# A change to a kernel

A Trainium2 kernel in raw Bass. Each change is traced through the code before it is run; then its result is given, and at the end why.

## The inputs

From the reference program:

~~~python
kernel_name = 'mk_hybrid_d1_jaxref_r8_5093e1'
~~~

The reference program's inputs, by name, type and shape:

~~~text
L0_attn_a_x: float32 [8, 256, 128]
L0_attn_a_Win: float32 [128, 512]
L0_attn_a_bin: float32 [512]
L0_attn_a_Wx: float32 [256, 40]
L0_attn_a_bx: float32 [40]
L0_attn_a_Wdt: float32 [8, 256]
L0_attn_a_bdt: float32 [256]
L0_attn_a_A_log: float32 [256, 16]
L0_attn_a_Dp: float32 [256]
L0_attn_a_Wout: float32 [256, 128]
L0_attn_a_bout: float32 [128]
L0_attn_b_ternary_factor_u: float32 [1024, 128]
L0_attn_b_ternary_factor_v: float32 [1024, 128]
L0_ffn_Wp1: float32 [128, 128]
L0_ffn_bp1: float32 [128]
L0_ffn_Wp2: float32 [128, 8]
L0_ffn_bp2: float32 [8]
L0_ffn_W1: float32 [8, 128, 256]
L0_ffn_b1: float32 [8, 256]
L0_ffn_W2: float32 [8, 256, 128]
L0_ffn_b2: float32 [8, 128]
L0_ffn_Wo: float32 [128, 128]
L0_ffn_bo: float32 [128]
~~~

## The kernel

This version passes the check below. Parts that the changes do not touch are left out, as marked.

~~~python
from contextlib import ExitStack
import concourse.bass as bass
# ... lines 3 to 8 stand in the diff
ACT = mybir.ActivationFunctionType
AX = mybir.AxisListType.X
P = 128
E_CONST = 2.718281828459045
LOG1P_SPLIT = 2.0 ** -7
def wait(eng, sem, value):
    if not isinstance(value, int) or value > 0:
        eng.wait_ge(sem, value)
class Chain:
    def __init__(self, eng, sem, base):
        self.eng, self.sem, self.count = eng, sem, base
    def __call__(self, instruction):
        self.count = self.count + 1
        instruction.then_inc(self.sem, 1)
        self.eng.wait_ge(self.sem, self.count)
def build(nc, x_in, Win, bin_, Wx, bx, Wdt, bdt, A_log, Dp, Wout, bout, Uf, Vf,
          Wp1, bp1, Wp2, bp2, W1, b1, W2, b2, Wo, bo, out):
    B, S, D = x_in.shape
    DI, NS = A_log.shape
    RK = Wdt.shape[0]
    KD = DI // P
    HB = B // 2
    HT = HB * S
    NBK = HT // 512
    CR = Uf.shape[0]
    NP = CR // P
    R = 64
    E, _, FH = W1.shape
    SB = S // P
    SCALE = 0.03125
    NIN = 2 * DI // P
    NBC = 2 * NS
    PARTS = 3 * NBC
# ... lines 42 to 46 left out
    with ExitStack() as ctx:
        def sb(name, shape, dt=F32):
            return ctx.enter_context(nc.sbuf_tensor(name, shape, dt))
        def sem(name):
            return ctx.enter_context(nc.semaphore(name))
        ps = ctx.enter_context(nc.psum_tensor("ps", [P, 8 * 512], F32))
        def bank(i, n=512, at=0):
            return ps[:, 512 * i + at:512 * i + at + n]
        x = sb("x", [P, B * S])
        hT = sb("hT", [P, B * S])
# ... lines 57 to 59 left out
        sel32 = sb("sel32", [PARTS, NBC], BF16)
        sel = sb("sel", [PARTS, NBC, P], BF16)
# ... lines 62 to 64 left out
        eps = sb("eps", [P, 2 * HB])
# ... lines 66 to 68 left out
        b12all = sb("b12all", [P, E, 3])
        win = sb("win", [P, 2 * DI])
        wx = sb("wx", [P, KD, PARTS + RK])
# ... lines 72 to 105 stand in the diff
        rstd = sb("rstd", [P, 2 * HB])
        g1 = sb("g1", [P, HB])
        rt = sb("rt", [1, 6, HB, E])
        rs = sb("rs", [1, 6, HB])
        idx = sb("idx", [1, 2 * B], U32)
        w1s = sb("w1s", [P, 2, FH])
        w2s = sb("w2s", [P, 2, 2, P])
# ... lines 113 to 129 stand in the diff
            sem("ln_tp"), sem("ln_hT"))
        rt_r1, rt_g, rt_r2, rt_d, rt_pow, rt_idx, rt_chain = (
            sem("rt_r1"), sem("rt_g"), sem("rt_r2"), sem("rt_d"), sem("rt_pow"), sem("rt_idx"),
            sem("rt_chain"))
        m_inp, m_silu, m_xp, m_bcf, m_parts, m_chain, m_dt, m_abs, m_e, m_ln, m_rel, m_u, m_y = (
            sem("m_inp"), sem("m_silu"), sem("m_xp"), sem("m_bcf"), sem("m_parts"), sem("m_chain"),
            sem("m_dt"), sem("m_abs"), sem("m_e"), sem("m_ln"), sem("m_rel"), sem("m_u"), sem("m_y"))
# ... lines 137 to 142 left out
        s_hC = [[sem(f"s_hC{r}{k}") for k in range(2)] for r in range(2)]
        s_sum = [[sem(f"s_sum{r}{k}") for k in range(2)] for r in range(2)]
        w1_ld = [sem(f"w1_ld{s}") for s in range(2)]
# ... lines 146 to 152 stand in the diff
        a_tau = [[sem(f"a_tau{r}{i}") for i in range(2)] for r in range(2)]
        a_qh = [[sem(f"a_qh{r}{i}") for i in range(2)] for r in range(2)]
# ... lines 155 to 160 stand in the diff
        st_out = sem("st_out")
        xv = x[:].rearrange("p (b k d) -> p b k d", b=B, k=SB)
        x_dram = x_in.rearrange("b (k p) d -> p b k d", p=P)
        out_dram = out.rearrange("b (k p) d -> p b k d", p=P)
        hTv = hT[:].rearrange("p (b s) -> p b s", s=S)
        LN_A0, LN_A1, LN_F1, LN_AT = 0, 2, 4, 8
        FIN_A, FIN_F1, FIN_AT, FIN_F2 = 0, 2, 6, 14
# ... lines 168 to 170 left out
        def runtime(v):
            return not isinstance(v, int)
        def at(v, scale, n):
            return bass.ds(v * scale, n) if runtime(v) else slice(v * scale, v * scale + n)
# ... lines 175 to 179 left out
        def cnt(eng, b, p):
            c = p // 2 + 1
            return snapped[eng.engine][c] if runtime(b) else 4 * b + c
        @block.sync
        def _(sp):
            for g in range(2):
                sp.dma_start(xv[:, g * HB:(g + 1) * HB], x_dram[:, g * HB:(g + 1) * HB]).then_inc(ld_x[g], 16)
                if g == 0:
                    sp.dma_start(win[:], Win).then_inc(ld_mamba, 16)
            wx_v = Wx.rearrange("(k p) n -> p k n", p=P)
            for i in range(3):
                sp.dma_start(wx[:, :, i * NBC:(i + 1) * NBC], wx_v[:, :, RK:]).then_inc(ld_mamba, 16)
            sp.dma_start(wx[:, :, PARTS:], wx_v[:, :, 0:RK]).then_inc(ld_mamba, 16)
            sp.dma_start(wdt[PARTS:PARTS + RK, :], Wdt).then_inc(ld_mamba, 16)
            sp.dma_start(wout[:], Wout.rearrange("(k p) n -> p k n", p=P)).then_inc(ld_late, 16)
            sp.dma_start(wp1[:], Wp1).then_inc(ld_late, 16)
# ... lines 196 to 203 stand in the diff
                for s in range(2):
                    wait(sp, rt_idx, (RT_A + 2 if runtime(i) or i >= 2 else RT_A + 1) if f == 0 else RT_AT + 2 * i + s + 1)
                    chosen.append(sp.value_load(idx[0:1, at(2 * i + (f * B + s), 1, 1)], min_val=0, max_val=E - 1))
                for s in range(2):
                    e = chosen[s]
                    wait(sp, f_h, 2 * j - 1 + s)
                    sp.dma_start(w1s[:, s, :], W1[bass.ds(e, 1), :, :].rearrange("a p n -> p (a n)")).then_inc(w1_ld[s], 16)
                    sp.dma_start(b12s[:, at(2 * i + s, 1, 1), :], b12all[:, bass.ds(e, 1), :]).then_inc(w1_ld[s], 16)
                for s in range(2):
                    wait(sp, f_r, 2 * j - 1 + s)
                    sp.dma_start(w2s[:, s, :, :], W2[bass.ds(chosen[s], 1), :, :].rearrange("a (c p) n -> p (a c) n", p=P))\
                        .then_inc(w2_ld[s], 16)
            sp.wait_ge(k_b12c, 1)
# ... lines 217 to 220 left out
            with sp.Fori(1, 4) as i:
                load_expert(1, i)
                sp.wait_ge(fin_x, FIN_F2 + i)
                sp.dma_start(out_dram[:, bass.ds(2 * i - 2, 2)], xv[:, bass.ds(2 * i - 2, 2)]).then_inc(st_out, 16)
            sp.wait_ge(fin_x, FIN_F2 + 4)
            sp.dma_start(out_dram[:, B - 2:B], xv[:, B - 2:B]).then_inc(st_out, 16)
            sp.wait_ge(st_out, 16 * 4)
        @block.gpsimd
        def _(pool):
            k = Chain(pool, k_pool, 0)
            k(pool.memset(ident[:], 0.0))
            k(pool.affine_select(out=ident[:], in_=ident[:], compare_op=ALU.not_equal, fill=1.0, base=0,
                                 pattern=[[-1, P]], channel_multiplier=1))
            k(pool.memset(sel32[:], 0.0))
# ... lines 235 to 241 stand in the diff
            k(pool.iota(iota8[:], pattern=[[1, E]], base=E, channel_multiplier=0, allow_small_or_imprecise_dtypes=True))
            def ln_rstd_(c, nb):
                n = SB * nb
                pool.wait_ge(ln_mv, c + 1)
                pool.tensor_tensor(veps[:, 0:n], mv[:, 0:n, 1], eps[:, 0:n], ALU.add).then_inc(ln_eps, 1)
                pool.wait_ge(ln_eps, c + 1)
                pool.tensor_tensor(rstd[:, 0:n], veps[:, 0:n], neghalf[:, 0:n], ALU.pow).then_inc(ln_rstd, 1)
            def rt_exp(r, nb):
                pool.wait_ge(rt_d, r + 1)
                pool.tensor_tensor(rt[:, 2, 0:nb], econst[:, 0:nb * E].rearrange("a (b e) -> a b e", e=E),
# ... lines 252 to 257 stand in the diff
                    if k == 0:
                        pool.wait_ge(s_Csb[r], J + 1)
                    wait(pool, s_sum[1 - r][k], J + r)
# ... lines 261 to 266 stand in the diff
                    for r in range(2):
                        scan_step(J, r)
                ln_rstd_(LN_A1 + g, HB)
# ... lines 270 to 275 stand in the diff
                    wait(pool, a_pv[p % 2], cnt(pool, b, p - 2))
                    pool.sem_inc(pool_passed, 1)
                    pool.tensor_scalar(qh[:, p % 2, i].rearrange("p k s -> p (k s)"), tau[:, i], 0.5, 0.5,
                                       ALU.mult, ALU.add).then_inc(a_qh[p % 2][i], 1)
            def batch(b, first=False, last=False):
                prepare(pool, b)
                for p in range(NP):
# ... lines 283 to 296 left out
        def _(act):
            act.dma_start(rows[0:NIN, :], bin_.rearrange("(c p) -> c p", p=P)).then_inc(ld_rows, 16)
            act.dma_start(rows[CB_DT:CB_DT + KD, :], bdt.rearrange("(c p) -> c p", p=P)).then_inc(ld_rows, 16)
            act.dma_start(rows[CB_DP:CB_DP + KD, :], Dp.rearrange("(c p) -> c p", p=P)).then_inc(ld_rows, 16)
            act.dma_start(rows[CB_BOUT:CB_BOUT + 1, :], bout.rearrange("(c p) -> c p", p=P)).then_inc(ld_rows, 16)
            act.dma_start(rows[CB_BO:CB_BO + 1, :], bo.rearrange("(c p) -> c p", p=P)).then_inc(ld_rows, 16)
            act.dma_start(rows[CB_BP1:CB_BP1 + 1, :], bp1.rearrange("(c p) -> c p", p=P)).then_inc(ld_rows, 16)
            bxr = bx.rearrange("(a n) -> a n", a=1)
            for i in range(3):
                act.dma_start(rows[CB_BX:CB_BX + 1, i * NBC:(i + 1) * NBC], bxr[:, RK:]).then_inc(ld_rows, 16)
            act.dma_start(rows[CB_BX:CB_BX + 1, PARTS:PARTS + RK], bxr[:, 0:RK]).then_inc(ld_rows, 16)
            act.dma_start(rows[CB_BX:CB_BX + 1, PARTS + RK:P], bxr[:, 0:P - PARTS - RK]).then_inc(ld_rows, 16)
            act.dma_start(b12rows[:, 0:FH], b1).then_inc(ld_rows, 16)
            act.dma_start(b12rows[:, FH:], b2).then_inc(ld_rows, 16)
            act.dma_start(alog[:].rearrange("p (k n) -> p k n", k=KD), A_log.rearrange("(k p) n -> p k n", p=P))\
                .then_inc(ld_scan, 16)
            def ln_copy(c, nb, tok, src):
                act.wait_ge(ln_tp, c + 1)
                act.activation(hT[:, tok], src, ACT.Copy).then_inc(ln_hT, 1)
            def fin_copy(f, nb, src, bias, scale):
                wait(act, fin_xp, f)
                act.activation(gT[:, 0:nb * S], src, ACT.Identity, bias=bias, scale=scale).then_inc(fin_gT, 1)
            def rt_gelu(r, nb, src):
                act.wait_ge(rt_r1, r + 1)
                act.activation(g1[:, 0:nb], src, ACT.Gelu, bias=cols[:, CB_BP1:CB_BP1 + 1]).then_inc(rt_g, 1)
            act.wait_ge(k_rows, 1)
            act.copy(cols[:], bank(7, ROWS)).then_inc(k_cols, 1)
            act.wait_ge(k_b12, 1)
            act.copy(b12all[:].rearrange("p e c -> p c e"), bank(6, 3 * E).rearrange("p (c e) -> p c e", e=E))\
                .then_inc(k_b12c, 1)
            act.wait_ge(ld_scan, 16)
            act.activation(negA[:], alog[:], ACT.Exp).then_inc(k_expA, 1)
# ... lines 329 to 336 stand in the diff
                                   ACT.Exp, scale=negA[:, at(n, 1, 1)]).then_inc(s_dA[r][k], 1)
                act.wait_ge(s_C[r], J + 1)
                wait(act, s_hC[r][1], J)
                act.copy(Csb[:, r], ps[:, 2 * 512:2 * 512 + HT]).then_inc(s_Csb[r], 1)
            for g in range(2):
                for t in range(2 * NIN):
                    mc, nb = (t % 2) + 2 * (t // 4), (t // 2) % 2
                    dst = (xs if mc < KD else zs)[:, mc % KD, nb * 512:(nb + 1) * 512]
# ... lines 345 to 348 left out
                for k in range(KD):
                    act.wait_ge(m_dt, 2 * g + k + 1)
                    act.activation(eb[:, k], ps[:, (4 + 2 * k) * 512:(6 + 2 * k) * 512], ACT.Abs,
                                   bias=cols[:, CB_DT + k:CB_DT + k + 1]).then_inc(m_abs, 1)
                for k in range(KD):
                    act.wait_ge(m_abs, 2 * g + k + 1)
                    act.activation(eb[:, k], eb[:, k], ACT.Exp, scale=-1.0).then_inc(m_e, 1)
# ... lines 356 to 365 stand in the diff
                act.wait_ge(fin_g, FIN_A + g + 1)
# ... lines 367 to 375 stand in the diff
                    wait(act, f_r, 2 * j - 1 + s)
                    act.wait_ge(f_h, 2 * j + s + 1)
                    for c in range(2):
                        ins = act.activation(gf[:, s, c], bank(s, S, c * S), ACT.Gelu,
                                             bias=b12s[:, at(2 * i + s, 1, 1), c])
                    ins.then_inc(f_g, 1)
# ... lines 382 to 401 stand in the diff
                act.copy(nat[:, p % 2].rearrange("p a c -> p (a c)"), bank(6)).then_inc(a_nat[p % 2], 1)
            def batch(b, first=False, last=False):
                prepare(act, b)
                for p in range(NP):
                    if not first:
                        if p == 3:
                            ln_copy(LN_AT - 1 + b, 1, prev_batch(b), bank(5, S))
                        if p == 4:
# ... lines 410 to 419 stand in the diff
            with act.Fori(1, B - 1) as b:
                batch(b)
            batch(B - 1, last=True)
            act.wait_ge(a_g[1], cnt(act, B, -1))
            fin_copy(FIN_AT + B - 1, 1, bank(7, S), 0.0, SCALE)
            ln_copy(LN_AT + B - 1, 1, slice((B - 1) * S, B * S), bank(5, S))
            rt_gelu(RT_AT + B - 1, 1, bank(5, 1))
# ... lines 427 to 432 left out
        def _(pe):
            def turn(dst, src, n=P):
                return pe.transpose(dst, src, ident[0:n, 0:n])
# ... lines 436 to 445 left out
            def rt_first(c, r, nb, b, dst):
                pe.wait_ge(ln_hT, c + 1)
                last = hTv[:, at(b, 1, nb), S - 1] if runtime(b) or nb == 1 else hTv[:, b:b + nb, S - 1]
                pe.matmul(dst[:, 0:nb], wp1[:], last, start=True, stop=True).then_inc(rt_r1, 1)
# ... lines 450 to 454 left out
            pe.wait_ge(k_pool, 2)
            pe.wait_ge(ld_rows, 16 * 13)
            turn(bank(7, ROWS), rows[:], ROWS).then_inc(k_rows, 1)
# ... lines 458 to 462 left out
            pe.wait_ge(ld_mamba, 16 * 6)
            def bcast(J, r, j, which):
                if which == 0:
                    wait(pe, s_uB[1 - r][1], J + r)
                else:
                    wait(pe, s_Csb[1 - r], J + r)
# ... lines 469 to 473 left out
            def add_up(J, r, stop=False):
                for k in range(2):
                    pe.wait_ge(s_hC[r][k], J + 1)
# ... lines 477 to 480 left out
            for g in range(2):
                pe.wait_ge(ln_hT, LN_A0 + 1 if g == 0 else LN_A1 + 1)
                if g:
                    pe.wait_ge(rt_d, RT_A + g)
                for t in range(2 * NIN):
# ... lines 486 to 488 left out
                    if t == 4 and g == 0:
                        pe.wait_ge(ln_hT, LN_A0 + 2)
# ... lines 491 to 499 left out
                for k in range(KD):
                    for nb in range(NBK):
                        pe.wait_ge(m_bcf, 2 * g + NBK)
                        ins = pe.matmul(bank(4 + 2 * k + nb), wdt[PARTS:PARTS + RK, k * P:(k + 1) * P],
                                        bcf[PARTS:PARTS + RK, nb * 512:(nb + 1) * 512], start=True, stop=True)
                    ins.then_inc(m_dt, 1)
# ... lines 506 to 512 stand in the diff
                for k in range(KD):
                    pe.wait_ge(m_abs, 2 * g + k + 1)
                    pe.wait_ge(m_rel, 2 * g + k + 1)
                    for nb in range(NBK):
                        pe.matmul(bank(4 + 2 * k + nb), diagD[:, k, :], xs[:, k, nb * 512:(nb + 1) * 512],
# ... lines 518 to 520 left out
                add_up(J0, 0)
                with pe.Fori(1, NS // 2) as j:
                    J = pe.snap(j + J0)
                    for which in range(2):
                        bcast(J, 0, j, which)
                    add_up(J - 1, 1)
                    for which in range(2):
# ... lines 528 to 534 stand in the diff
                        ins = pe.matmul(bank(nb), wout[:, k, :], yT[:, k, nb * 512:(nb + 1) * 512],
                                        start=(k == 0), stop=(k == KD - 1))
                ins.then_inc(fin_g, 1)
                fin_turn(FIN_A + g, HB, ps[:, 2 * 512:2 * 512 + HT])
# ... lines 539 to 550 stand in the diff
                for s in range(2):
                    pe.wait_ge(w1_ld[s], 32 * j + 32)
                    wait(pe, f_g, 2 * j - 1 + s)
                    for c in range(2):
                        ins = pe.matmul(bank(s, S, c * S), w1s[:, s, c * P:(c + 1) * P],
                                        hT[:, bass.ds(i * 2 * S + s * S, S) if runtime(i) else slice((2 * i + s) * S, (2 * i + s + 1) * S)],
                                        start=True, stop=True)
                    ins.then_inc(f_h, 1)
            def ffn_second(f, i):
                j = 4 * f + i
                for s in range(2):
                    pe.wait_ge(w2_ld[s], 16 * j + 16)
                    wait(pe, f_rT, 2 * j - 1 + s)
# ... lines 564 to 573 left out
            with pe.Fori(1, 4) as i:
                ffn_hidden(0, i)
                fin_turn(FIN_F1 - 1 + i, 2, bank(4))
# ... lines 577 to 601 stand in the diff
                ins.then_inc(a_nt[p % 2], 1)
            def turn_qh(b, p):
                wait(pe, a_qhT[(p - 1) % 2], cnt(pe, b, p - 1))
                for i in range(2):
                    pe.wait_ge(a_qh[p % 2][i], cnt(pe, b, p))
# ... lines 607 to 610 left out
            def qhT_u(b, p):
                pe.wait_ge(a_nat[p % 2], cnt(pe, b, p))
                wait(pe, a_v12[(p - 1) % 2], cnt(pe, b, p - 1))
# ... lines 614 to 617 left out
            def qh_v(b, p):
                pe.wait_ge(a_qhT[p % 2], cnt(pe, b, p))
                for t in range(SB):
                    for i in range(2):
                        ins = pe.matmul(ps[i * R:(i + 1) * R, 4 * 512:4 * 512 + S], nat[:, p % 2, SB + t, i * R:(i + 1) * R],
                                        qhT[:, i, t, :], start=(t == 0), stop=(t == SB - 1))
# ... lines 624 to 639 stand in the diff
                            ln_turn(LN_AT - 1 + b, 1, bank(5, S))
                        if p == 4:
# ... lines 642 to 644 left out
                    if not (last and p == NP - 1):
# ... lines 646 to 650 left out
                    if not (last and p >= NP - 2):
                        if not first:
                            if p == 1:
                                pe.wait_ge(fin_x, FIN_AT + b)
                            if p == 3:
                                pe.wait_ge(ln_hT, LN_AT + b)
# ... lines 657 to 660 left out
                        project(b, p + 2)
                    qh_v(b, p)
# ... lines 663 to 674 stand in the diff
            batch(B - 1, last=True)
            sum_pair(B - 1, NP - 1)
            fin_turn(FIN_AT + B - 1, 1, bank(5, S))
            pe.wait_ge(fin_x, FIN_AT + B)
            ln_turn(LN_AT + B - 1, 1, bank(5, S))
            rt_first(LN_AT + B - 1, RT_AT + B - 1, 1, B - 1, bank(5))
            rt_second(RT_AT + B - 1, 1, bank(5))
            pe.wait_ge(rt_d, RT_AT + B)
# ... lines 683 to 692 left out
        def _(dve):
            def ln_stats(c, nb, blk):
# ... lines 695 to 697 left out
                wait(dve, ln_h, c)
                dve.wait_ge(ln_stat, c + 1)
                dve.sem_inc(dve_passed, 1)
# ... lines 701 to 703 left out
            def ln_norm(c, nb, blk, xh=None):
                wait(dve, ln_tp, c)
# ... lines 706 to 710 left out
                if xh is not None:
                    dve.wait_ge(ln_h, c + 1)
                    whole = blk(0, SB * nb)
                    dve.tensor_tensor(x[:, whole], x[:, whole], hs[:, 0:SB * nb * P], ALU.add).then_inc(ln_xh, 1)
            def fin_add(f, nb, tok, src):
                dve.wait_ge(fin_xp, f + 1)
                dve.tensor_tensor(x[:, tok], src, x[:, tok], ALU.add).then_inc(fin_x, 1)
                dve.wait_ge(fin_x, f + 1)
            def rt_logits(r, nb, src):
# ... lines 720 to 724 left out
                dve.tensor_tensor(rt[:, 1, 0:nb], rt[:, 0, 0:nb], rs[:, 0, 0:nb].unsqueeze(2).to_broadcast([1, nb, E]),
                                  ALU.subtract).then_inc(rt_d, 1)
# ... lines 727 to 740 left out
            def blocks(start, scale=1):
                def blk(i, n=1):
                    if runtime(start):
                        return bass.ds(start * P + i * P, n * P)
                    return slice((start + i) * P, (start + i + n) * P)
                return blk
            dve.memset(dA[:, :, :, 0], 0.0).then_inc(k_dve, 1)
            for g in range(2):
                dve.wait_ge(ld_x[g], 16)
# ... lines 750 to 756 stand in the diff
            ins.then_inc(k_dve, 1)
            dve.wait_ge(k_expA, 1)
            dve.tensor_scalar(negA[:], negA[:], -1.0, None, ALU.mult).then_inc(k_dve, 1)
            def scan_step(J, r):
                for k in range(2):
                    if k == 0:
                        dve.wait_ge(s_B[r], J + 1)
                    wait(dve, s_scan[1 - r][k], J + r)
                    dve.tensor_tensor(dBu[:, k], ps[:, 0:HT], u[:, k], ALU.mult).then_inc(s_uB[r][k], 1)
                for k in range(2):
                    dve.wait_ge(s_dA[r][k], J + 1)
                    dve.wait_ge(s_uB[r][k], J + 1)
# ... lines 769 to 788 stand in the diff
                                      cols[:, CB_DT + k:CB_DT + k + 1], 0.0, ALU.add, ALU.max).then_inc(m_rel, 1)
                for k in range(KD):
# ... lines 791 to 805 stand in the diff
                with dve.Fori(J0 + 1, J0 + NS // 2) as J:
                    for r in range(2):
                        scan_step(J, r)
                for k in range(KD):
                    dve.wait_ge(s_sum[1][k], J0 + NS // 2)
                    dve.tensor_tensor(yT[:, k], ps[:, (4 + 2 * k) * 512:(6 + 2 * k) * 512], zs[:, k], ALU.mult)\
                        .then_inc(m_y, 1)
                fin_add(FIN_A + g, HB, slice(g * HT, (g + 1) * HT), ps[:, 2 * 512:2 * 512 + HT])
# ... lines 814 to 820 stand in the diff
                j = 4 * f + i
                for s in range(2):
                    if s == 0:
                        wait(dve, fin_g, 2 + j)
                    dve.wait_ge(f_r, 2 * j + s + 1)
                    dve.tensor_scalar(rT[:, s * S:(s + 1) * S], bank(2 + 3 * s, S), b12s[:, at(2 * i + s, 1, 1), 2],
                                      None, ALU.add).then_inc(f_rT, 1)
            ffn_bias(0, 0)
            dve.wait_ge(ln_xh, XH_A + 2)
            with dve.Fori(1, 4) as i:
                fin_add(FIN_F1 - 1 + i, 2, bass.ds(i * 2 * S - 2 * S, 2 * S), bank(4))
                ln_stats(LN_F1 - 1 + i, 2, blocks(i * 4 - 4))
                ffn_bias(0, i)
                ln_norm(LN_F1 - 1 + i, 2, blocks(i * 4 - 4))
            fin_add(FIN_F1 + 3, 2, slice(6 * S, 8 * S), bank(4))
# ... lines 836 to 844 stand in the diff
                for p in range(NP):
                    if not first and p == 1:
                        fin_add(FIN_AT - 1 + b, 1, prev_batch(b), bank(5, S))
                    wait(dve, a_pv[(p - 1) % 2], cnt(dve, b, p - 1))
                    dve.wait_ge(a_t[p % 2], cnt(dve, b, p))
# ... lines 850 to 852 left out
                    if not first:
# ... lines 854 to 859 left out
                        if p == 6:
                            rt_choose(RT_AT - 1 + b, 1, bass.ds(b + (B - 1), 1) if runtime(b) else slice(B + b - 1, B + b))
                    if not (last and p >= NP - 2):
# ... lines 863 to 869 stand in the diff
            batch(0, first=True)
            with dve.Fori(1, B - 1) as b:
                batch(b)
            batch(B - 1, last=True)
            fin_add(FIN_AT + B - 1, 1, slice((B - 1) * S, B * S), bank(5, S))
            ln_stats(LN_AT + B - 1, 1, blocks(2 * B - 2))
            ln_norm(LN_AT + B - 1, 1, blocks(2 * B - 2), xh=True)
# ... lines 877 to 879 left out
            dve.wait_ge(ln_xh, XH_AT + B)
# ... lines 881 to 902 left out
~~~

## The check

Each version is built for the chip and then run in the instruction-level simulator with its race detector on. The run must end, and the outputs must be finite and agree with the reference within bounds. A version can fail by a data race, a semaphore race, a deadlock, NaN or inf, wrong values, a read of memory that it has not written, or a refusal by the build. The simulator fills memory that was never written with NaN and refuses most reads of bytes that still belong to an earlier tile. The race detector takes semaphore waits and drains, with what follows from them, as order. Queue order serves between TensorE's matmuls and transposes, except in the row-tile case below; on another engine it does not order a compute instruction's write after an earlier compute instruction's read, whatever the distance. It also counts as data races, when nothing orders them, two engines on one PSUM bank and 32-partition quadrant, reads included; two matmuls from different row tiles of one tiling mode into one bank and quadrant; and two Pool instructions in which different Q7 cores both read or both write the same 16 partitions, the cores being counted from each operand's start partition. A wait on an engine's compute instruction covers its earlier compute instructions. Most reads of SBUF or PSUM bytes last written under another tensor's name are refused, padding included.

## Change 1, to the kernel above

~~~diff
--- before.py
+++ after.py
@@ -3,6 +3,7 @@
 from concourse import mybir
 F32 = mybir.dt.float32
 BF16 = mybir.dt.bfloat16
+F32R = mybir.dt.float32r
 U32 = mybir.dt.uint32
 U8 = mybir.dt.uint8
 ALU = mybir.AluOpType
@@ -72,34 +73,12 @@
         wdt = sb("wdt", [PARTS + RK, DI])
         alog = sb("alog", [P, KD * NS])
         wout = sb("wout", [P, KD, P])
-        unat = sb("unat", [P, NP, P])
-        vnat = sb("vnat", [P, NP, P])
-        uvfT = sb("uvfT", [P, 2, CR])
+        uvnat = sb("uvnat", [P, 2, NP, P])
+        uvnat_pair = [sb(f"uvnat_pair{n}", [P, 2, NP, P], F32R) for n in range(2)]
         wp1 = sb("wp1", [P, P])
         wp2 = sb("wp2", [P, E])
         bp2r = sb("bp2r", [1, E])
         wo = sb("wo", [P, P])
-        negA = sb("negA", [P, KD * NS])
-        diagD = sb("diagD", [P, KD, P])
-        xs = sb("xs", [P, KD, HT])
-        zs = sb("zs", [P, KD, HT])
-        eb = sb("eb", [P, KD, HT])
-        lnb = sb("lnb", [P, KD, HT])
-        delta = sb("delta", [P, KD, HT])
-        u = sb("u", [P, KD, HT])
-        poly = sb("poly", [P, 2, HT])
-        small = sb("small", [P, HT], U8)
-        bcf = sb("bcf", [PARTS + RK, HT])
-        res = sb("res", [PARTS, HT])
-        parts = sb("parts", [PARTS, HT], BF16)
-        mid = sb("mid", [PARTS, HT], BF16)
-        dA = sb("dA", [P, 2, HB, S])
-        dBu = sb("dBu", [P, 2, HT])
-        h = sb("h", [P, 2, HT])
-        hC = sb("hC", [P, 2, HT])
-        Csb = sb("Csb", [P, 2, HT])
-        yT = eb
-        bo3 = sb("bo3", [P, 1])
         stats = sb("stats", [P, 2 * HB, 6])
         mv = sb("mv", [P, 2 * HB, 2])
         veps = sb("veps", [P, 2 * HB])
@@ -113,17 +92,47 @@
         b12s = sb("b12s", [P, B, 3])
         gf = sb("gf", [P, 2, 2, S])
         rT = sb("rT", [P, 2 * S])
+        negA = sb("negA", [P, KD * NS])
+        diagD = sb("diagD", [P, KD, P])
+        bo3 = sb("bo3", [P, 1])
+        with ExitStack() as scan_ctx:
+            def early(name, shape, dt=F32):
+                return scan_ctx.enter_context(nc.sbuf_tensor(name, shape, dt))
+            xs = early("xs", [P, KD, HT])
+            zs = early("zs", [P, KD, HT])
+            eb = early("eb", [P, KD, HT])
+            lnb = early("lnb", [P, KD, HT])
+            delta = early("delta", [P, KD, HT])
+            u = early("u", [P, KD, HT])
+            poly = early("poly", [P, 2, HT])
+            small = early("small", [P, HT], U8)
+            bcf = early("bcf", [PARTS + RK, HT])
+            res = early("res", [PARTS, HT])
+            parts = early("parts", [PARTS, HT], BF16)
+            mid = early("mid", [PARTS, HT], BF16)
+            dA = early("dA", [P, 2, HB, S])
+            dBu = early("dBu", [P, 2, HT])
+            h = early("h", [P, 2, HT])
+            hC = early("hC", [P, 2, HT])
+            Csb = early("Csb", [P, 2, HT])
+            yT = eb
+        uvfT = [sb(f"uvfT{n}", [P, 2, CR], F32R) for n in range(2)]
+        hT_pair = [sb(f"hT_pair{n}", [P, B * S], F32R) for n in range(2)]
+        uvT_pair = [sb(f"uvT_pair{n}", [P, 2, 2 * S], F32R) for n in range(2)]
+        v12T_pair = [sb(f"v12T_pair{n}", [P, 2, 2 * S], F32R) for n in range(2)]
         uvT = sb("uvT", [P, 2, 2 * S])
         nat = sb("nat", [P, 2, 4, P])
         tau = sb("tau", [P, 2, SB * S])
         qh = sb("qh", [P, 2, 2, SB, S])
         qhT = sb("qhT", [P, 2, SB, S])
-        v12T = sb("v12T", [P, 2, 2 * S])
         ld_x = [sem(f"ld_x{i}") for i in range(2)]
-        ld_rows, ld_mamba, ld_late, ld_scan = sem("ld_rows"), sem("ld_mamba"), sem("ld_late"), sem("ld_scan")
+        ld_rows, ld_mamba, ld_late, ld_nat, ld_scan = (
+            sem("ld_rows"), sem("ld_mamba"), sem("ld_late"), sem("ld_nat"), sem("ld_scan"))
         k_pool, k_dve, k_rows, k_cols, k_b12, k_b12c = (
             sem("k_pool"), sem("k_dve"), sem("k_rows"), sem("k_cols"), sem("k_b12"), sem("k_b12c"))
-        k_expA, k_uvf, k_uvfT = sem("k_expA"), sem("k_uvf"), sem("k_uvfT")
+        k_expA, k_nat, k_natlow, k_uvf, k_uvfT, k_split, k_hTlow = (
+            sem("k_expA"), sem("k_nat"), sem("k_natlow"), sem("k_uvf"), sem("k_uvfT"), sem("k_split"), sem("k_hTlow"))
+        m_poly, m_polypool, m_partspool = sem("m_poly"), sem("m_polypool"), sem("m_partspool")
         fin_g, fin_gT, fin_xp, fin_x = sem("fin_g"), sem("fin_gT"), sem("fin_xp"), sem("fin_x")
         ln_stat, ln_mv, ln_eps, ln_rstd, ln_h, ln_xh, ln_tp, ln_hT = (
             sem("ln_stat"), sem("ln_mv"), sem("ln_eps"), sem("ln_rstd"), sem("ln_h"), sem("ln_xh"),
@@ -146,7 +155,9 @@
         w2_ld = [sem(f"w2_ld{s}") for s in range(2)]
         f_h, f_g, f_r, f_rT = sem("f_h"), sem("f_g"), sem("f_r"), sem("f_rT")
         a_pr = [sem(f"a_pr{r}") for r in range(2)]
+        a_uvh = [sem(f"a_uvh{r}") for r in range(2)]
         a_uv = [sem(f"a_uv{r}") for r in range(2)]
+        a_uvT = [sem(f"a_uvT{r}") for r in range(2)]
         a_nt = [sem(f"a_nt{r}") for r in range(2)]
         a_nat = [sem(f"a_nat{r}") for r in range(2)]
         a_f = [sem(f"a_f{r}") for r in range(2)]
@@ -155,6 +166,7 @@
         a_t = [sem(f"a_t{r}") for r in range(2)]
         a_qhT = [sem(f"a_qhT{r}") for r in range(2)]
         a_pv = [sem(f"a_pv{r}") for r in range(2)]
+        a_v12h = [sem(f"a_v12h{r}") for r in range(2)]
         a_v12 = [sem(f"a_v12{r}") for r in range(2)]
         a_g = [sem(f"a_g{r}") for r in range(2)]
         pool_passed, dve_passed = sem("pool_passed"), sem("dve_passed")
@@ -196,8 +208,8 @@
             sp.dma_start(wp2[:], Wp2).then_inc(ld_late, 16)
             sp.dma_start(bp2r[:], bp2.rearrange("(a e) -> a e", a=1)).then_inc(ld_late, 16)
             sp.dma_start(wo[:], Wo).then_inc(ld_late, 16)
-            sp.dma_start(unat[:], Uf.rearrange("(c p) d -> p c d", p=P)).then_inc(ld_late, 16)
-            sp.dma_start(vnat[:], Vf.rearrange("(c p) d -> p c d", p=P)).then_inc(ld_late, 16)
+            sp.dma_start(uvnat[:, 0], Uf.rearrange("(c p) d -> p c d", p=P)).then_inc(ld_nat, 16)
+            sp.dma_start(uvnat[:, 1], Vf.rearrange("(c p) d -> p c d", p=P)).then_inc(ld_nat, 16)
             def load_expert(f, i):
                 j = 4 * f + i
                 chosen = []
@@ -235,7 +247,6 @@
             for i in range(3):
                 k(pool.affine_select(out=sel32[:], in_=sel32[:], compare_op=ALU.not_equal, fill=1.0,
                                      base=-NBC * i, pattern=[[-1, NBC]], channel_multiplier=1))
-            k(pool.tensor_copy(sel[:], sel32[:].unsqueeze(2).to_broadcast([PARTS, NBC, P])))
             k(pool.memset(neghalf[:], -0.5))
             k(pool.memset(econst[:], E_CONST))
             k(pool.memset(eps[:], 1e-5))
@@ -252,6 +263,37 @@
                                    rt[:, 1, 0:nb], ALU.pow).then_inc(rt_pow, 1)
             for g in range(2):
                 ln_rstd_(LN_A0 + g, HB)
+            k(pool.tensor_copy(sel[:], sel32[:].unsqueeze(2).to_broadcast([PARTS, NBC, P])))
+            def split_weights():
+                pool.wait_ge(ld_nat, 32)
+                pool.tensor_copy(uvnat_pair[0][:], uvnat[:]).then_inc(k_nat, 1)
+                pool.wait_ge(k_nat, 1)
+                pool.tensor_tensor(uvnat_pair[1][:], uvnat[:], uvnat_pair[0][:].bitcast(F32), ALU.subtract)\
+                    .then_inc(k_natlow, 1)
+            def split_stream(i):
+                tok = slice(2 * i * S, (2 * i + 2) * S)
+                pool.wait_ge(ln_hT, LN_F1 + i + 1)
+                pool.tensor_copy(hT_pair[0][:, tok], hT[:, tok]).then_inc(k_split, 1)
+                pool.wait_ge(k_split, i + 1)
+                pool.tensor_tensor(hT_pair[1][:, tok], hT[:, tok], hT_pair[0][:, tok].bitcast(F32), ALU.subtract)\
+                    .then_inc(k_hTlow, 1)
+            def front(g):
+                k_ = Chain(pool, m_partspool, 4 * g)
+                pool.wait_ge(m_bcf, 2 * g + 2)
+                k_(pool.tensor_copy(parts[:], bcf[0:PARTS, :]))
+                k_(pool.tensor_tensor(res[:], bcf[0:PARTS, :], parts[:], ALU.subtract))
+                k_(pool.tensor_copy(mid[2 * NBC:PARTS, :], res[2 * NBC:PARTS, :]))
+                k_(pool.tensor_copy(parts[NBC:2 * NBC, :], res[NBC:2 * NBC, :]))
+                pool.tensor_tensor(parts[2 * NBC:PARTS, :], res[2 * NBC:PARTS, :], mid[2 * NBC:PARTS, :], ALU.subtract)\
+                    .then_inc(m_parts, 1)
+                k_ = Chain(pool, m_polypool, 3 * g)
+                pool.wait_ge(m_parts, g + 1)
+                pool.wait_ge(m_e, 2 * g + 2)
+                k_(pool.tensor_scalar(hC[:, 0], eb[:, 1], 1.0 / 3.0, -0.5, ALU.mult, ALU.add))
+                k_(pool.tensor_tensor(hC[:, 1], hC[:, 0], eb[:, 1], ALU.mult))
+                k_(pool.tensor_scalar(hC[:, 0], hC[:, 1], 1.0, None, ALU.add))
+                pool.tensor_tensor(poly[:, 1], hC[:, 0], eb[:, 1], ALU.mult).then_inc(m_poly, 1)
+                pool.wait_ge(m_poly, g + 1)
             def scan_step(J, r):
                 for k in range(2):
                     pool.wait_ge(s_scan[r][k], J + 1)
@@ -261,6 +303,9 @@
                     pool.tensor_tensor(hC[:, k], h[:, k], Csb[:, r], ALU.mult).then_inc(s_hC[r][k], 1)
             for g in range(2):
                 J0 = g * NS // 2
+                front(g)
+                if g == 0:
+                    split_weights()
                 for r in range(2):
                     scan_step(J0, r)
                 with pool.Fori(J0 + 1, J0 + NS // 2) as J:
@@ -270,6 +315,9 @@
                 rt_exp(RT_A + g, HB)
             for i in range(4):
                 ln_rstd_(LN_F1 + i, 2)
+                if i:
+                    split_stream(i - 1)
+            split_stream(3)
             def qh_step(b, p):
                 for i in range(2):
                     pool.wait_ge(a_tau[p % 2][i], cnt(pool, b, p))
@@ -329,8 +377,10 @@
             for g in range(2):
                 ln_copy(LN_A0 + g, HB, slice(g * HT, (g + 1) * HT), ps[:, 4 * g * 512:4 * g * 512 + HT])
             act.wait_ge(k_cols, 1)
-            def scan_step(J, r, j):
+            def scan_step(J, r, j, first=False):
                 for k in range(2):
+                    if first:
+                        act.wait_ge(m_u, 2 * g + k + 1)
                     wait(act, s_scan[1 - r][k], J + r)
                     n = k * NS + r + 2 * j
                     act.activation(dA[:, k, :, 1:], delta[:, k].rearrange("p (b s) -> p b s", s=S)[:, :, 1:],
@@ -356,10 +406,9 @@
                 for k in range(KD):
                     act.wait_ge(m_e, 2 * g + k + 1)
                     act.activation(lnb[:, k], eb[:, k], ACT.Ln, bias=1.0).then_inc(m_ln, 1)
-                act.wait_ge(m_u, 2 * g + 2)
                 J0 = g * NS // 2
                 for r in range(2):
-                    scan_step(J0, r, 0)
+                    scan_step(J0, r, 0, first=True)
                 with act.Fori(1, NS // 2) as j:
                     for r in range(2):
                         scan_step(j + J0, r, j)
@@ -367,9 +416,10 @@
                 fin_copy(FIN_A + g, HB, ps[:, 0:HT], cols[:, CB_BOUT:CB_BOUT + 1], 1.0)
                 ln_copy(LN_A1 + g, HB, slice(g * HT, (g + 1) * HT), ps[:, 0:HT])
                 rt_gelu(RT_A + g, HB, bank(2, HB))
-            for i in range(4):
+            for i in range(8):
+                low, w, c = i // 4, i // 2 % 2, i % 2
                 act.wait_ge(k_uvf, i + 1)
-                act.copy(uvfT[:, i // 2, (i % 2) * 512:(i % 2 + 1) * 512], bank(4 + i)).then_inc(k_uvfT, 1)
+                act.copy(uvfT[low][:, w, c * 512:(c + 1) * 512], bank(4 + i % 4)).then_inc(k_uvfT, 1)
             def ffn_gelu(f, i):
                 j = 4 * f + i
                 for s in range(2):
@@ -382,20 +432,21 @@
             def ffn_fin(f, fi):
                 act.wait_ge(fin_g, fi - (B if f else 0) + 1)
                 fin_copy(fi, 2, bank(3), bo3[:, 0:1], 0.3)
-            def ffn1_tail(i):
-                ffn_fin(0, FIN_F1 + i)
-                ln_copy(LN_F1 + i, 2, at(i, 2 * S, 2 * S), bank(7))
             ffn_gelu(0, 0)
             with act.Fori(1, 4) as i:
                 ffn_fin(0, FIN_F1 + i - 1)
                 ffn_gelu(0, i)
                 ln_copy(LN_F1 + i - 1, 2, bass.ds(i * 2 * S - 2 * S, 2 * S), bank(7))
-            ffn1_tail(3)
+            ffn_fin(0, FIN_F1 + 3)
             def tanh_step(b, p):
                 for i in range(2):
                     act.wait_ge(a_f[p % 2], cnt(act, b, p))
                     wait(act, a_qh[(p - 1) % 2][i], cnt(act, b, p - 1))
                     act.activation(tau[:, i], bank(i), ACT.Tanh, scale=0.5).then_inc(a_tau[p % 2][i], 1)
+            def uvT_step(b, p):
+                act.wait_ge(a_uv[p % 2], cnt(act, b, p))
+                wait(act, a_nt[p % 2], cnt(act, b, p - 2))
+                act.mul(uvT[:, p % 2], bank(5), SCALE).then_inc(a_uvT[p % 2], 1)
             def nat_step(b, p):
                 act.wait_ge(a_nt[p % 2], cnt(act, b, p))
                 wait(act, a_pv[p % 2], cnt(act, b, p - 2))
@@ -410,10 +461,15 @@
                             rt_gelu(RT_AT - 1 + b, 1, bank(5, 1))
                     if not (last and p == NP - 1):
                         tanh_step(b, p + 1)
+                        if not (last and p == NP - 2):
+                            uvT_step(b, p + 2)
                         nat_step(b, p + 1)
                     if not first and p == 0:
                         act.wait_ge(a_g[1], cnt(act, b, -1))
                         fin_copy(FIN_AT - 1 + b, 1, bank(7, S), 0.0, SCALE)
+            uvT_step(0, 0)
+            ln_copy(LN_F1 + 3, 2, slice(6 * S, 8 * S), bank(7))
+            uvT_step(0, 1)
             tanh_step(0, 0)
             nat_step(0, 0)
             batch(0, first=True)
@@ -506,7 +562,7 @@
                 pe.wait_ge(m_parts, g + 1)
                 J0 = g * NS // 2
                 pe.wait_ge(m_silu, 8 * g + 8)
-                pe.wait_ge(k_pool, 7)
+                pe.wait_ge(k_pool, 11)
                 for which in range(2):
                     bcast(J0, 0, 0, which)
                 pe.wait_ge(k_dve, 3)
@@ -528,7 +584,7 @@
                         bcast(J, 1, j, which)
                     add_up(J, 0)
                 add_up(J0 + NS // 2 - 1, 1, stop=True)
-                pe.wait_ge(ld_late, 16 * 7)
+                pe.wait_ge(ld_late, 16 * 5)
                 for nb in range(NBK):
                     for k in range(KD):
                         pe.wait_ge(m_y, 2 * g + k + 1)
@@ -539,12 +595,15 @@
                 ln_turn(LN_A1 + g, HB, ps[:, 0:HT])
                 rt_first(LN_A1 + g, RT_A + g, HB, g * HB, bank(2))
                 rt_second(RT_A + g, HB, bank(2))
-            for i in range(4):
-                src = unat if i < 2 else vnat
-                for c in range(4):
-                    ins = turn(bank(4 + i, P, c * P), src[:, 4 * (i % 2) + c, :])
+            pe.wait_ge(k_natlow, 1)
+            for i in range(8):
+                low, w, c = i // 4, i // 2 % 2, i % 2
+                if low:
+                    pe.wait_ge(k_uvfT, i - 3)
+                for n in range(4):
+                    ins = turn(bank(4 + i % 4, P, n * P), uvnat_pair[low][:, w, 4 * c + n, :].bitcast(F32))
                 ins.then_inc(k_uvf, 1)
-            pe.wait_ge(k_uvfT, 4)
+            pe.wait_ge(k_uvfT, 8)
             pe.wait_ge(rt_d, RT_A + 2)
             def ffn_hidden(f, i):
                 j = 4 * f + i
@@ -577,25 +636,30 @@
                 ffn_second(0, i)
                 ln_turn(LN_F1 - 1 + i, 2, bank(7))
                 ffn_out(0, i)
+            def split_matmul(dst, stationary, moving, start=True, stop=True):
+                for n, (i, j) in enumerate(((0, 0), (0, 1), (1, 0))):
+                    ins = pe.matmul(dst, stationary[i], moving[j], start=start and n == 0, stop=stop and n == 2)
+                return ins
             def project(b, p):
-                tok = b if not runtime(b) else b
                 off = p // NP
-                src = hT[:, bass.ds(b * S + off * S, S) if runtime(b) else slice((b + off) * S, (b + off + 1) * S)]
-                wait(pe, a_uv[(p - 1) % 2], cnt(pe, b, p - 1))
+                tok = bass.ds(b * S + off * S, S) if runtime(b) else slice((b + off) * S, (b + off + 1) * S)
+                cols_p = slice((p % NP) * P, (p % NP + 1) * P)
+                wait(pe, a_uvT[(p - 1) % 2], cnt(pe, b, p - 1))
                 for w in range(2):
-                    ins = pe.matmul(bank(5, S, w * S), uvfT[:, w, (p % NP) * P:(p % NP + 1) * P], src,
-                                    start=True, stop=True)
+                    ins = split_matmul(bank(5, S, w * S), [a[:, w, cols_p] for a in uvfT],
+                                       [a[:, tok] for a in hT_pair])
                 ins.then_inc(a_pr[p % 2], 1)
             def messages(b, p):
                 pe.wait_ge(a_uv[p % 2], cnt(pe, b, p))
                 wait(pe, a_tau[(p - 1) % 2][1], cnt(pe, b, p - 1))
                 for k in range(SB):
                     for i in range(2):
-                        ins = pe.matmul(bank(i, S, k * S), uvT[i * R:(i + 1) * R, p % 2, k * P:(k + 1) * P],
-                                        uvT[i * R:(i + 1) * R, p % 2, S:2 * S], start=True, stop=True)
+                        head = [uvT_pair[n][i * R:(i + 1) * R, p % 2] for n in range(2)]
+                        ins = split_matmul(bank(i, S, k * S), [a[:, k * P:(k + 1) * P] for a in head],
+                                           [a[:, S:2 * S] for a in head])
                 ins.then_inc(a_f[p % 2], 1)
             def turn_uv(b, p):
-                pe.wait_ge(a_uv[p % 2], cnt(pe, b, p))
+                pe.wait_ge(a_uvT[p % 2], cnt(pe, b, p))
                 wait(pe, a_nat[(p - 1) % 2], cnt(pe, b, p - 1))
                 for i in range(4):
                     ins = turn(bank(6, P, i * P), uvT[:, p % 2, i * P:(i + 1) * P])
@@ -624,16 +688,17 @@
                 ins.then_inc(a_pv[p % 2], 1)
             def sum_pair(b, p):
                 pe.wait_ge(a_v12[p % 2], cnt(pe, b, p))
-                for w, nat_w in enumerate((unat, vnat)):
-                    ins = pe.matmul(bank(7, S), nat_w[:, p % NP, :], v12T[:, p % 2, w * S:(w + 1) * S],
-                                    start=(p % NP == 0 and w == 0), stop=(p % NP == NP - 1 and w == 1))
+                for w in range(2):
+                    ins = split_matmul(bank(7, S), [a[:, w, p % NP, :] for a in uvnat_pair],
+                                       [a[:, p % 2, w * S:(w + 1) * S] for a in v12T_pair],
+                                       start=(p % NP == 0 and w == 0), stop=(p % NP == NP - 1 and w == 1))
                 ins.then_inc(a_g[p % 2], 1)
             def batch(b, first=False, last=False):
                 prepare(pe, b)
                 for p in range(NP):
                     if not first:
                         if p in (1, 3, 4, 5):
-                            pe.wait_ge(a_uv[(p + 1) % 2], cnt(pe, b, p + 1))
+                            pe.wait_ge(a_uvT[(p + 1) % 2], cnt(pe, b, p + 1))
                         if p == 1:
                             fin_turn(FIN_AT - 1 + b, 1, bank(5, S))
                         if p == 3:
@@ -663,12 +728,14 @@
                     if not (last and p == NP - 1):
                         turn_uv(b, p + 1)
             fin_turn(FIN_F1 + 3, 2, bank(4))
+            pe.wait_ge(k_hTlow, 1)
             project(0, 0)
             ln_turn(LN_F1 + 3, 2, bank(7))
             project(0, 1)
             messages(0, 0)
             turn_uv(0, 0)
             pe.wait_ge(ln_hT, LN_F1 + 4)
+            pe.wait_ge(k_hTlow, 4)
             batch(0, first=True)
             with pe.Fori(1, B - 1) as b:
                 batch(b)
@@ -750,7 +817,7 @@
                 ln_stats(LN_A0 + g, HB, blocks(g * 2 * HB))
                 ln_norm(LN_A0 + g, HB, blocks(g * 2 * HB))
             dve.wait_ge(k_cols, 1)
-            dve.wait_ge(k_pool, 11)
+            dve.wait_ge(k_pool, 10)
             dve.tensor_scalar(bo3[:], cols[:, CB_BO:CB_BO + 1], 0.3, None, ALU.mult).then_inc(k_dve, 1)
             for k in range(KD):
                 ins = dve.tensor_scalar(diagD[:, k, :], ident[:], cols[:, CB_DP + k:CB_DP + k + 1], None, ALU.mult)
@@ -769,20 +836,13 @@
                     wait(dve, s_hC[1 - r][k], J + r)
                     dve.tensor_tensor_scan(h[:, k], dA[:, k].rearrange("p b s -> p (b s)"), dBu[:, k], 0.0,
                                            ALU.mult, ALU.add).then_inc(s_scan[r][k], 1)
-            FRONT = 18
+            FRONT = 10
             for g in range(2):
                 k_ = Chain(dve, m_chain, g * FRONT)
                 for nb in range(NBK):
                     dve.wait_ge(m_xp, 2 * g + nb + 1)
                     dve.tensor_scalar(bcf[:, nb * 512:(nb + 1) * 512], ps[0:PARTS + RK, (4 + nb) * 512:(5 + nb) * 512],
                                       cols[0:PARTS + RK, CB_BX:CB_BX + 1], None, ALU.add).then_inc(m_bcf, 1)
-                dve.wait_ge(m_bcf, 2 * g + 2)
-                k_(dve.tensor_copy(parts[:], bcf[0:PARTS, :]))
-                k_(dve.tensor_tensor(res[:], bcf[0:PARTS, :], parts[:], ALU.subtract))
-                k_(dve.tensor_copy(mid[2 * NBC:PARTS, :], res[2 * NBC:PARTS, :]))
-                k_(dve.tensor_copy(parts[NBC:2 * NBC, :], res[NBC:2 * NBC, :]))
-                dve.tensor_tensor(parts[2 * NBC:PARTS, :], res[2 * NBC:PARTS, :], mid[2 * NBC:PARTS, :], ALU.subtract)\
-                    .then_inc(m_parts, 1)
                 for k in range(KD):
                     dve.wait_ge(m_abs, 2 * g + k + 1)
                     dve.tensor_scalar(delta[:, k], ps[:, (4 + 2 * k) * 512:(6 + 2 * k) * 512],
@@ -791,15 +851,18 @@
                     dve.wait_ge(m_e, 2 * g + k + 1)
                     e = eb[:, k]
                     k_(dve.tensor_scalar(small[:], e, LOG1P_SPLIT, None, ALU.is_lt))
-                    k_(dve.tensor_scalar(poly[:, 0], e, 1.0 / 3.0, -0.5, ALU.mult, ALU.add))
-                    k_(dve.tensor_tensor(poly[:, 1], poly[:, 0], e, ALU.mult))
-                    k_(dve.scalar_tensor_tensor(out=poly[:, 0], in0=poly[:, 1], scalar=1.0, in1=e, op0=ALU.add,
-                                                op1=ALU.mult))
+                    if k == 0:
+                        k_(dve.tensor_scalar(dBu[:, 0], e, 1.0 / 3.0, -0.5, ALU.mult, ALU.add))
+                        k_(dve.tensor_tensor(dBu[:, 1], dBu[:, 0], e, ALU.mult))
+                        k_(dve.scalar_tensor_tensor(out=poly[:, 0], in0=dBu[:, 1], scalar=1.0, in1=e, op0=ALU.add,
+                                                    op1=ALU.mult))
+                    else:
+                        dve.wait_ge(m_poly, g + 1)
                     dve.wait_ge(m_ln, 2 * g + k + 1)
-                    k_(dve.copy_predicated(lnb[:, k], small[:], poly[:, 0]))
+                    k_(dve.copy_predicated(lnb[:, k], small[:], poly[:, k]))
                     k_(dve.tensor_tensor(delta[:, k], delta[:, k], lnb[:, k], ALU.add))
-                    k_(dve.tensor_tensor(u[:, k], delta[:, k], xs[:, k], ALU.mult))
-                    dve.sem_inc(m_u, 1)
+                    dve.tensor_tensor(u[:, k], delta[:, k], xs[:, k], ALU.mult).then_inc(m_u, 1)
+                dve.wait_ge(m_u, 2 * g + 2)
                 J0 = g * NS // 2
                 for r in range(2):
                     scan_step(J0, r)
@@ -814,7 +877,7 @@
                 ln_stats(LN_A1 + g, HB, blocks(g * 2 * HB))
                 ln_norm(LN_A1 + g, HB, blocks(g * 2 * HB), xh=XH_A + g)
                 if g == 0:
-                    dve.wait_ge(ld_late, 16 * 7)
+                    dve.wait_ge(ld_late, 16 * 5)
                 rt_logits(RT_A + g, HB, bank(2))
                 rt_choose(RT_A + g, HB, slice(g * HB, (g + 1) * HB))
             def ffn_bias(f, i):
@@ -836,9 +899,12 @@
             ln_stats(LN_F1 + 3, 2, blocks(12))
             def uv_step(b, p):
                 wait(dve, a_f[p % 2], cnt(dve, b, p - 2))
-                wait(dve, a_nt[p % 2], cnt(dve, b, p - 2))
                 dve.wait_ge(a_pr[p % 2], cnt(dve, b, p))
-                dve.tensor_scalar(uvT[:, p % 2], bank(5), SCALE, None, ALU.mult).then_inc(a_uv[p % 2], 1)
+                dve.tensor_scalar(uvT_pair[0][:, p % 2], bank(5), SCALE, None, ALU.mult).then_inc(a_uvh[p % 2], 1)
+                dve.wait_ge(a_uvh[p % 2], cnt(dve, b, p))
+                dve.scalar_tensor_tensor(out=uvT_pair[1][:, p % 2], in0=bank(5), scalar=SCALE,
+                                         in1=uvT_pair[0][:, p % 2].bitcast(F32), op0=ALU.mult, op1=ALU.subtract)\
+                    .then_inc(a_uv[p % 2], 1)
             def batch(b, first=False, last=False):
                 prepare(dve, b)
                 prev = blocks(b * 2 - 2)
@@ -863,7 +929,10 @@
                         uv_step(b, p + 2)
                     wait(dve, a_g[p % 2], cnt(dve, b, p - 2))
                     dve.wait_ge(a_pv[p % 2], cnt(dve, b, p))
-                    dve.tensor_copy(v12T[:, p % 2], bank(4)).then_inc(a_v12[p % 2], 1)
+                    dve.tensor_copy(v12T_pair[0][:, p % 2], bank(4)).then_inc(a_v12h[p % 2], 1)
+                    dve.wait_ge(a_v12h[p % 2], cnt(dve, b, p))
+                    dve.tensor_tensor(v12T_pair[1][:, p % 2], bank(4), v12T_pair[0][:, p % 2].bitcast(F32), ALU.subtract)\
+                        .then_inc(a_v12[p % 2], 1)
             uv_step(0, 0)
             ln_norm(LN_F1 + 3, 2, blocks(12))
             uv_step(0, 1)
~~~

### Trace

1. The diff, hunk by hunk.
- Hunk 1: the `F32R` name.
- Hunks 2 and 3: `uvnat` plus `uvnat_pair` replace `unat` and `vnat`. The scan buffers move into `scan_ctx`. After it closes, `uvfT`, `hT_pair`, `uvT_pair`, `v12T_pair`, `uvT`, `nat`, `tau`, `qh`, `qhT` take its bytes. New semaphores follow.
- Hunks 4 and 5: `a_uvh`, `a_uvT`, `a_v12h`.
- Hunk 6: factor loads count on `ld_nat`.
- Hunks 7 to 10 (Pool): the `sel` copy moves after `ln_rstd_`; `split_weights`, `split_stream`, `front(g)` are added.
- Hunks 11 to 15 (ACT): `m_u` waits per `k`; eight `uvfT` copies; `ffn1_tail` is split; `uvT_step` is added.
- Hunks 16 to 21 (PE): `k_pool` 11, `ld_late` 5, eight groups of transposes, `split_matmul`, `a_uvT` waits, `k_hTlow` waits.
- Hunks 22 to 27 (DVE): `k_pool` 10; `FRONT = 10` with a shorter front; `uv_step` and `v12T_pair` in two parts.

2. Does the shared SBUF fit, and is it free? With B=8, S=256, HT=1024, the scan set comes to about 109 KiB per partition and the later set to about 72 KiB, so the total falls. First writers of the later set are ACT's `uvfT` copies, which wait `k_uvf`. PE sets that after the second half's `wout` matmuls, themselves behind `m_y`, `s_hC` and `s_sum`. Every scan reader is behind those, so the reuse is ordered, and each new name is written under that name before it is read.

3. Are the `k_pool` numbers right? Pool's `k` calls: memset 1, affine_select 2, `sel32` memset 3, three selects 4 to 6, `neghalf` 7, `econst` 8, `eps` 9, iota 10, `sel` 11. DVE's `wait_ge(k_pool, 10)` needs no `sel`; PE's `wait_ge(k_pool, 11)` covers it. They agree. `ld_late` drops from 7 to 5 because two loads moved to `ld_nat`, which is waited at 32.

4. Is `front(g)` safe across Q7 cores? `mid[2 * NBC:PARTS, :]` starts at partition 64, so core 0 serves partitions that core 4 served in the preceding `res[:]`. The Trainium skill's GPSIMD page says consecutive Pool instructions are no barrier between cores and asks for a semaphore wait. `Chain` waits after each call, and `m_parts` is waited after the last. `m_partspool` gets 4 per half with base `4 * g`, and `m_polypool` gets 3 with base `3 * g`; both match. `hC` serves as scratch: in the second half PE's earlier reads of it precede `m_xp`, hence `m_bcf`. Closed.

5. Does the DVE chain count agree with its base? In the old code, each half made 4 chained calls for `parts`, `res`, `mid`, `parts`, then 7 per `k` (`small`, two `poly` steps, `scalar_tensor_tensor`, `copy_predicated`, `delta`, `u`): 4 + 14 = 18, equal to `FRONT = 18`. So nothing else feeds `m_chain` in the old code.

6. The same count in the new code, for g = 0, with base 0.
- k = 0: `small` 1, `dBu[:, 0]` 2, `dBu[:, 1]` 3, `poly[:, 0]` 4, `copy_predicated` 5, `delta` add 6. The `u` product no longer uses `k_`; it carries `.then_inc(m_u, 1)`.
- k = 1: `small` 7, then `dve.wait_ge(m_poly, g + 1)`, which is no chained call, `copy_predicated` 8, `delta` add 9.
`m_chain` ends the first half at 9. The constant says `FRONT = 10`.

7. What does the mismatch do at g = 1? `k_ = Chain(dve, m_chain, g * FRONT)` starts with count 10. The first call is `k_(dve.tensor_scalar(small[:], e, LOG1P_SPLIT, None, ALU.is_lt))`. `self.count` becomes 11, the instruction raises `m_chain` from 9 to 10, and `self.eng.wait_ge(self.sem, self.count)` asks for 11. The next increment of `m_chain` is the following call on the same DVE queue, behind this wait.

8. Could another line supply the missing increment? Every use of `k_` in the DVE half loop is printed, since the hunks join the visible `m_rel` lines. The added Pool chains use `m_partspool` and `m_polypool`. The added DVE increments go to `m_u`, `a_uvh`, `a_uv`, `a_v12h`, `a_v12`. The old exact match at 18 rules out an increment in the omitted lines. So DVE stops at `m_chain` 10, short of 11. ACT then waits for `m_u` 3 and PE for `s_uB` of the second half, and neither comes.

9. Does anything fail before that point? Path of the first half: Pool `front(0)` waits `m_bcf` 2 and then `m_e` 2, both supplied by DVE and ACT without `m_poly`. DVE for k = 1 waits `m_poly` 1, which Pool raises after `m_parts`. No cycle there. `dBu` scratch is read last by the chained `poly[:, 0]` call, whose wait precedes `scan_step`'s `dBu` write. ACT's `dA` write for k waits `m_u` k+1, which follows `delta[:, k]`. In the second half, Pool's writes to `parts` and `poly[:, 1]` come after `m_bcf` 3 and 4, which DVE issues after its own g = 0 reads and PE's. No race is seen.

10. Are the late pieces sound? `split_matmul` in `messages` runs `start` at n = 0 and `stop` at n = 2 in bank `i`, each group closing before the next opens there, with the two row tiles in banks 0 and 1. `uvfT`, `hT_pair`, `uvT_pair`, `v12T_pair` and `uvnat_pair` are all written as `F32R`, and the FP32 reads are bitcasts. `uvT_step` reads bank 5 after `a_uv`, and `project` rewrites it only after `a_uvT`. `uv_step` waits `a_f` of p-2, which follows PE's `a_uv` wait, so the rewrite of `uvT_pair` is ordered. VectorE takes one PSUM input in each new instruction, as the skill's PSUM page requires. No refusal shows.

11. Weighing: the new buffers, Pool work and split operands close on their waits. The chain constant does not: nine increments against a base of ten, on every schedule, in the second half of the front. The run is expected to stop with DVE waiting for `m_chain` to reach 11, so the forecast is a hang.

Verdict before the run: it deadlocks (chance of passing: 3 in 100).

### Result

The version deadlocked.

~~~text
DeadlockException: Deadlock detected!
simulate(): machine quiescent with 32 timeline(s) still parked — deadlock:
  core 0 I-1751: parked on SemWait { wait: SyncWait { sync_type: semaphore, id: 162, ant_name: Some("s_uB01"), wait_mode: sem_ge_imm, wait_value: Some(9), wait_reg: None }, receive_overhead_ns: 29 }
  core 0 I-3768: parked on SemWait { wait: SyncWait { sync_type: semaphore, id: 147, ant_name: Some("m_chain"), wait_mode: sem_ge_imm, wait_value: Some(11), wait_reg: None }, receive_overhead_ns: 7 }
[cut]
~~~

## Trying a fix

Steps 6 and 7 of the trace found it: DVE is parked on `m_chain` at 11, asked by the first `small` call of the second half, while nine chained calls left it at 9 against `FRONT = 10`. `s_uB01` at 9 is PE waiting downstream. The base has to be 9.

~~~diff
--- before.py
+++ after.py
@@ -837,5 +837,5 @@
                     dve.tensor_tensor_scan(h[:, k], dA[:, k].rearrange("p b s -> p (b s)"), dBu[:, k], 0.0,
                                            ALU.mult, ALU.add).then_inc(s_scan[r][k], 1)
-            FRONT = 10
+            FRONT = 9
             for g in range(2):
                 k_ = Chain(dve, m_chain, g * FRONT)
~~~

With `FRONT = 9` the second half starts its chain at 9, so its first call raises `m_chain` to 10 and waits for 10; both halves make nine chained calls. No other line uses the constant. The remaining risk is a second fault that the stop hid: the split attention operands, `uvT_pair` and `v12T_pair` reuse, the `k_hTlow` waits, or accuracy. None of that has run yet, which lowers the odds somewhat. Chance of passing: 77 in 100.

The patched version passed the check.

The run confirms that a base of 9 lets the second half's chain proceed and that, in the simulator, no second fault lay behind the stop; the patched version was not run on a chip. The patch cures the fault. It adds no order and gives up no overlap or other part of the change. `m_partspool` with `4 * g` and `m_polypool` with `3 * g` already match their printed calls.

## Why change 1 failed

The rule comes from `Chain.__call__`: it counts up, raises the semaphore by one and waits on the same engine for its own count, so its base has to equal what the semaphore already holds. Before the change, `FRONT = 18` equalled the chained calls of one half. A chip would likely hang too, since no instruction supplies the awaited value; the Trainium skill's page on debugging hangs names unsatisfiable semaphore waits as a cause.

The trace in hindsight. The forecast of a deadlock was right, and steps 5 to 8 decided it. Step 8's "PE for `s_uB` of the second half" fits the printed `s_uB01` wait: `bcast` with `r` = 1 waits for `J + r`, which is 9 at J0 = 8.

Step 2's "about 109 KiB" is right. The scan set has twelve buffers of 8 KiB (`xs`, `zs`, `eb`, `lnb`, `delta`, `u`, `poly`, `h`, `hC`, `Csb`, `dA`, `dBu`), then `small` 1, `bcf` 4, `res` 4, `parts` 2 and `mid` 2.

Step 2's ordering through `s_sum` and step 4's through `m_xp` rest partly on left-out lines. The pass of the patched version settles the doubts of steps 2, 4, 9 and 10 for the simulator.

To carry over. When calls are added to or taken out of a counted semaphore chain whose base is a multiple of a per-iteration constant, recount the chained calls of one iteration, branches included, and compare the sum with that constant.
